# State-space mixer on table-quantised input, low-rank layer and block-sparse feed-forward

A Trainium2 kernel in raw Bass, and a series of changes to it. Each change is traced through the code, then its result is given.

The kernel runs eight groups of eight channel slots for each half of the tokens; SP loads weights, TensorE projects into PSUM, ScalarE applies activations and makes high parts, and VectorE does the convolution taps, scores, gating and low parts. The input is first quantised with a step size and zero point taken from a table: 31 masks `Relu(|x| - threshold)` from ScalarE steer predicated copies into `dsel` and `zsel` on VectorE. The first half's selection runs before the groups; the second half's 31 steps are spread over the slots of groups 1 to 6 and slot 0 of group 7, the `finish` group, whose eight slots also quantise one piece each. The mask buffers are `masks[0]` and `masks[1]`, the latter being the upper half of `acc`, which also holds the input columns. Explicit semaphores order the engines: `mask_done`, with `mask_free` in the first half and `mask_used` in the second, passes the masks, `x_in` and `x_again` count the column loads, and a low-rank layer and a feed-forward stage follow.

## The inputs

The reference program's inputs, by name, type and shape:

~~~text
x: float32 [32, 32, 512]
condB_thresholds: float32 [32]
condB_deltas: float32 [32]
condB_zeropoints: float32 [32]
itok_B_0_23: int32 [32]
L0_attn_in_proj_w: float32 [18560, 512]
L0_attn_conv_w: float32 [10240, 1, 4]
L0_attn_conv_b: float32 [10240]
L0_attn_dt_bias: float32 [128]
L0_attn_A_log: float32 [128]
L0_attn_D: float32 [128]
L0_attn_norm_w: float32 [8192]
L0_attn_out_w: float32 [512, 8192]
L0_cond2_W: float32 [512, 512]
L0_cond2_b: float32 [512]
L0_cond2_lora_As: float32 [32, 512, 16]
L0_cond2_lora_Bs: float32 [32, 16, 512]
L0_ffn_c1_w: float32 [16, 512]
L0_ffn_c2_w: float32 [1792, 16]
L0_ffn_w1: float32 [1792, 512]
L0_ffn_w2t: float32 [1792, 512]
~~~

## The kernel

This version passes the check below. Parts that the changes do not touch are left out, as marked.

~~~python
from contextlib import ExitStack
import concourse.bass as bass
from concourse import mybir
F32 = mybir.dt.float32
BF16 = mybir.dt.bfloat16
I32 = mybir.dt.int32
F32R = mybir.dt.float32r
ALU = mybir.AluOpType
ACT = mybir.ActivationFunctionType
AX = mybir.AxisListType
P = 128
B, L, HID = 32, 32, 512
TOK = B * L
TILES = TOK // P
HALF = TOK // 2
HT = TILES // 2
NB = P // L
K = HID // P
H, HP, NST, GROUPS, CK = 128, 64, 128, 8, 4
INTER = H * HP
GS = INTER // GROUPS
CTILES = INTER // P
SLOTS = CTILES // GROUPS
HEADS = 2
EPS = 1e-5
LEVELS = 32
NTH = 32
STEPS = NTH - 1
TABLE = NTH + 1
ROUND = 12582912.0
MASKED = -1e30
LORA = 32 * 16
LORA_SCALE = 2.0
FF, BLK, RANK = 1792, 32, 16
NCH = 2
FC = FF // NCH
FT = FC // P
FW = FC // 2
SEQ_HALF = HALF // L
PAR = HID
P_CW, P_CB, P_D, P_NW = PAR, PAR + CK, PAR + CK + 1, PAR + CK + 2
WO = PAR + CK + 3
BC_PAR = 2 * HID
WBC = 2 * HID + 2 * (CK + 1)
RING = 4
AHEAD = 2
PAIRS = SLOTS // 2
PH = 2 * HEADS
QSLOTS = (1, 3, 4, 5, 6)
def build(nc, x_rows, x_cols, th, deltas, zps, itok, w_raw, w_out, w_bc, w_dt, dt_bias, a_log,
          lora_a, lora_b, w2, b2, c1, c2, w1, w2t, out):
    with ExitStack() as ctx:
        def sb(name, shape, dt=F32):
            return ctx.enter_context(nc.sbuf_tensor(name, shape, dt))
        def sem(name):
            return ctx.enter_context(nc.semaphore(name))
        def wait(eng, s, value):
            if not isinstance(value, int) or value > 0:
                eng.wait_ge(s, value)
        ident = sb("ident", [P, P])
        neg_ident = sb("neg_ident", [P, P])
        ident16 = sb("ident16", [P, P], BF16)
        same_seq = sb("same_seq", [P, P])
        upto = sb("upto", [P, P])
        above = sb("above", [P, P])
        eye_pos = sb("eye_pos", [P, L])
        future = sb("future", [P, L])
# ... lines 68 to 72 left out
        acc = sb("acc", [P, TILES, HID])
        xh = sb("xh", [P, K, TOK], F32R)
        xl = sb("xl", [P, K, TOK], F32R)
        c1s = sb("c1s", [P, K, RANK])
        c1h, c1l = sb("c1h", [P, K, RANK], F32R), sb("c1l", [P, K, RANK], F32R)
        bl = sb("bl", [P, K])
        idx_i = sb("idx_i", [P, B], I32)
        idx_f = sb("idx_f", [P, B])
        pick = sb("pick", [P, K, B])
        tmpb = sb("tmpb", [P, B])
        mixer = ExitStack()
        def mx(name, shape, dt=F32):
            return mixer.enter_context(nc.sbuf_tensor(name, shape, dt))
        QN = K * HALF
        absx, dsel, zsel = mx("absx", [P, QN]), mx("dsel", [P, QN]), mx("zsel", [P, QN])
        masks = [mx("mask0", [P, QN])[:, :], acc[:, HT:TILES, :].rearrange("p t n -> p (t n)")]
        absx, dsel, zsel = absx[:, :], dsel[:, :], zsel[:, :]
        tabs = mx("tabs", [P, 3, TABLE])
        cell = mx("cell", [P, len(QSLOTS), 2])
        tneg = mx("tneg", [P, TABLE])
        tmin = mx("tmin", [P, 1])
        twork = mx("twork", [P, 2, NTH])
# ... lines 95 to 105 left out
        wbh, wbl = mx("wbh", [P, 2 * HID], F32R), mx("wbl", [P, 2 * HID], F32R)
        xc = mx("xc", [P, 2, HALF])
        xs = mx("xs", [P, 2, HALF])
        xt = mx("xt", [P, 2, HT, P])
        bct = mx("bct", [P, 2, HALF])
# ... lines 111 to 127 left out
        def dt_work():
            return ([t[:, :, :, :].rearrange("p j e i -> p (j e i)") for t in (m1, dec, ddt)]
                    + [sco[:, :], y2[:, :]])
# ... lines 131 to 137 left out
        x1T = linear.enter_context(nc.sbuf_tensor("x1T", [P, K, TOK], F32))
        la, lb, wl = (linear.enter_context(nc.sbuf_tensor(n, [P, K, HID], F32)) for n in ("la", "lb", "wl"))
        hm = linear.enter_context(nc.sbuf_tensor("hm", [P, K, HALF], F32))
# ... lines 141 to 144 left out
        stage = staging.enter_context(nc.sbuf_tensor("stage", [P, 2, FF], F32))
# ... lines 146 to 148 left out
        ps = {n: ctx.enter_context(nc.psum_tensor("ps_" + n, [P, 512], F32))
# ... lines 150 to 189 left out
        def run_groups(eng, body):
            body(0, 0)
            with eng.Fori(1, GROUPS - 1) as g:
                body(g, 0, quant=True)
            body(GROUPS - 1, 0, finish=True)
            body(GROUPS, 1)
            with eng.Fori(GROUPS + 1, 2 * GROUPS) as g:
                body(g, 1)
            body(2 * GROUPS, 2)
        def weights_at_rest(eng):
            for r in range(AHEAD):
                eng.wait_ge(raw_in[r], 16 * (2 * CTILES // 2 + 1))
                eng.wait_ge(wo_in[r], 16 * (2 * CTILES // RING + 1))
            eng.wait_ge(wbc_in, 16 * (2 * GROUPS + 1))
        def is_at(g, value):
            return isinstance(g, int) and g == value
        def seqs(ap):
            return ap.rearrange("p (b t) -> p b t", t=L)
        def piece(i):
            w = HALF // 2
            return i // 2, slice((i % 2) * w, (i % 2 + 1) * w)
        def quant_step(g, s):
            return len(QSLOTS) * (g - 1) + (QSLOTS.index(s) if s in QSLOTS else 0)
        @block.sync
        def _(sp):
            for i, t in enumerate((th, deltas, zps)):
                sp.dma_start(tabs[:, i, 0:NTH], t.partition_broadcast(P)).then_inc(tab_in, 16)
            xi = masks[1].rearrange("p (k t) -> p k t", k=K)
            sp.dma_start(xi, x_cols[:, :, 0:HALF]).then_inc(x_in, 16)
            sp.dma_start(wdt[:, :], w_dt).then_inc(dt_in, 16)
            sp.dma_start(bias_dt[:, :], dt_bias.partition_broadcast(P)).then_inc(dt_in, 16)
# ... lines 221 to 226 left out
            for dst, src in ((c1s[:, :, :], c1), (bl[:, :], b2), (idx_i[:, :], itok.partition_broadcast(P))):
                sp.dma_start(dst, src).then_inc(small_in, 16)
            sp.wait_ge(mask_used, 1)
            sp.dma_start(xi, x_cols[:, :, 0:HALF]).then_inc(x_again, 16)
            def group(g, half, quant=False, finish=False):
                if half == 2:
                    return
                d = g - half * GROUPS
                for s in range(SLOTS):
                    n = g * SLOTS + s
                    wait(sp, wl_done, n + 1)
                    sp.dma_start(wraw[:, s % 2, :], w_raw[d * SLOTS + s + AHEAD]).then_inc(raw_in[s % 2], 16)
                    wait(sp, y2_done, n - 1)
                    wait(sp, wol_done, n - 1)
                    r = (s + AHEAD) % RING
                    sp.dma_start(wo[:, r, :], w_out[d * SLOTS + s + AHEAD]).then_inc(wo_in[r], 16)
                    if s == 1:
                        sp.wait_ge(bc_act, 2 * (g + 1))
                        sp.wait_ge(wbl_done, g + 1)
                        sp.dma_start(wbc[:, :], w_bc[d + 1]).then_inc(wbc_in, 16)
                    if is_at(g, 0) and s == 2:
                        sp.wait_ge(xl_done, 1)
                        sp.dma_start(xi, x_cols[:, :, HALF:TOK]).then_inc(x_in, 16)
                    if finish and s == 0:
                        sp.wait_ge(mask_used, STEPS)
                        sp.dma_start(xi, x_cols[:, :, HALF:TOK]).then_inc(x_again, 16)
                    if is_at(g, GROUPS) and s == 0:
                        sp.wait_ge(q_done, 16)
                        sp.dma_start(acc[:, HT:TILES, :], x_rows[:, HT:TILES, :]).then_inc(acc_in, 16)
                    if s % 2 == 0:
                        sp.wait_ge(sco_done, g * PAIRS + s // 2 + 1)
                        wait(sp, y_done, n)
                        for q in range(NB):
                            rows = slice(q * L, (q + 1) * L)
                            sp.dma_start(bd[rows, q, :], sco[rows, :]).then_inc(bd_in, 16)
            run_groups(sp, group)
            sp.wait_ge(evac_done, 2 * GROUPS)
            sp.wait_ge(gsq_done, 2 * CTILES)
            weights_at_rest(sp)
            for dst, src in ((la, lora_a), (wl, w2), (lb, lora_b)):
                sp.dma_start(dst[:, :, :], src).then_inc(lin_in, 16)
            sp.dma_start(c2s[:, :], c2).then_inc(c2_in, 16)
            w2v = w2t.rearrange("p (c n) -> p c n", n=FF)
            for i in range(2 * K):
                if i >= 2:
                    sp.wait_ge(sl_done, i - 1)
                src = w1[:, i, :] if i < K else w2v[:, i - K, :]
                sp.dma_start(stage[:, i % 2, :], src).then_inc(stage_in[i % 2], 16)
            with sp.Fori(0, TILES) as t:
# ... lines 276 to 279 left out
        def _(pool):
# ... lines 281 to 287 left out
            pool.wait_ge(const_ones, 1)
            def select(dst, src, op, fill, base, pattern, cm, step):
                if step:
                    pool.wait_ge(const_sel, step)
                nc.gpsimd.affine_select(out=dst, in_=src, compare_op=op, fill=fill, base=base,
                                        pattern=pattern, channel_multiplier=cm).then_inc(const_sel, 1)
            o_, s_, u_, a_, i_ = [t[:, :].rearrange("p (q i) -> p q i", q=NB)
                                  for t in (ones, same_seq, upto, above, ident)]
            select(s_, o_, ALU.is_ge, 0.0, 0, [[-L, NB], [0, L]], 1, 0)
            select(s_, s_, ALU.is_ge, 0.0, L - 1, [[L, NB], [0, L]], -1, 1)
            select(u_, s_, ALU.is_ge, 0.0, 0, [[L, NB], [1, L]], -1, 2)
            select(i_, o_, ALU.is_equal, 0.0, 0, [[L, NB], [1, L]], -1, 3)
            select(a_, s_, ALU.is_gt, 0.0, 0, [[-L, NB], [-1, L]], 1, 4)
            pool.wait_ge(const_sel, 5)
            nc.gpsimd.tensor_scalar(neg_ident[:, :], ident[:, :], -1.0, None, ALU.mult).then_inc(const_done, 1)
            nc.gpsimd.tensor_copy(ident16[:, :], ident[:, :]).then_inc(const_done, 1)
            nc.gpsimd.memset(bd[:, :, :], 0.0).then_inc(const_done, 1)
            def root(g):
                pool.wait_ge(var_read, g)
                nc.gpsimd.tensor_tensor(r4[:, :], v4[:, :], half_neg[:, :], ALU.pow).then_inc(r_done, 1)
            def group(g, half, quant=False, finish=False):
                for s in range(SLOTS if half < 2 else 1):
                    n = g * SLOTS + s
                    if s % 2 == 0 and half < 2:
                        pool.wait_ge(grp_done, g + 1)
                        if s == 0 and is_at(g, 0):
# ... lines 314 to 337 left out
        def _(pe):
            def three(dst, terms, start=True, stop=True):
                for i, (sh, sl, mh, ml) in enumerate(terms):
                    pe.matmul(dst, sh, mh, start=(start and i == 0), stop=False)
                    pe.matmul(dst, sh, ml, start=False, stop=False)
                    mm = pe.matmul(dst, sl, mh, start=False, stop=(stop and i == len(terms) - 1))
                return mm
            def project(dst, hi, lo, half):
                tok = slice(half * HALF, (half + 1) * HALF)
                return three(dst[:, :], [(hi[:, k * P:(k + 1) * P], lo[:, k * P:(k + 1) * P],
                                          xh[:, k, tok], xl[:, k, tok]) for k in range(K)])
            def dt_projection(half):
                pe.wait_ge(wdl_done, 1)
                for j in range(HT):
                    at = (half * HT + j) * P
                    mm = three(pT[:, j * H:(j + 1) * H],
                               [(xh[:, k, at:at + P], xl[:, k, at:at + P], wdh[:, k * H:(k + 1) * H],
                                 wdl[:, k * H:(k + 1) * H]) for k in range(K)])
                mm.then_inc(dtp_done, 1)
            def running_sums(half):
                pe.wait_ge(dts_done, half + 1)
                pe.wait_ge(const_sel, 5)
                for j in range(HT):
                    mm = pe.matmul(pT[:, j * H:(j + 1) * H], upto[:, :], m1[:, :, :, :].rearrange(
                        "p j e i -> p (j e i)")[:, j * H:(j + 1) * H], start=True, stop=True)
                mm.then_inc(cum_mm, 1)
            def group(g, half, quant=False, finish=False):
                first = is_at(g, 0)
                new_half = first or is_at(g, GROUPS)
                if new_half:
                    pe.wait_ge(xl_done, 1 if first else 2)
                for s in range(SLOTS if half < 2 else 2):
                    n = g * SLOTS + s
# ... lines 371 to 374 left out
                    def b_proj():
                        pe.wait_ge(wbl_done, g + 1)
                        wait(pe, conv_done, SLOTS * g)
                        project(pX, wbh[:, 0:HID], wbl[:, 0:HID], half).then_inc(bc_proj, 1)
                    def c_proj():
                        wait(pe, gate_done, SLOTS * g)
                        project(pG, wbh[:, HID:2 * HID], wbl[:, HID:2 * HID], half).then_inc(bc_proj, 1)
                    def x_projection():
                        pe.wait_ge(wl_done, n + 1)
                        if s == 0:
                            pe.wait_ge(bc_conv, 2 * g + 1)
                        else:
                            pe.wait_ge(conv_done, n)
                        project(pX, wh[:, b0, 0:HID], wl_[:, b0, 0:HID], half).then_inc(x_proj, 1)
                    def gate_projection():
                        if s == 0:
                            pe.wait_ge(bc_conv, 2 * g + 2)
                        else:
                            pe.wait_ge(gate_done, n)
                        if s == 2:
                            wait(pe, var_read, g)
                        project(pG, wh[:, b0, HID:2 * HID], wl_[:, b0, HID:2 * HID], half).then_inc(g_proj, 1)
                    def turn_x():
                        pe.wait_ge(xs_done, n)
                        pe.wait_ge(exp_done, g * PAIRS + (s - 1) // 2 + 1 if s else g * PAIRS)
                        for j in range(HT):
                            mm = pe.transpose(pT[:, j * P:(j + 1) * P], xs[:, b1, j * P:(j + 1) * P], ident[:, :])
                        mm.then_inc(t_done, 1)
# ... lines 403 to 443 left out
                    def score_products():
                        pe.wait_ge(bc_act, 2 * (g + 1))
                        wait(pe, y2_done, SLOTS * g)
                        for j in range(HT):
                            mm = pe.matmul(pY[:, j * P:(j + 1) * P], bct[:, 0, j * P:(j + 1) * P],
                                           bct[:, 1, j * P:(j + 1) * P], start=True, stop=True)
                        mm.then_inc(cb_mm, 1)
                    def square_sums():
                        wait(pe, gacc_done, SLOTS * g)
                        if own:
                            pe.wait_ge(gate_done, n + 1)
                        for j in range(HT):
                            mm = pe.matmul(pG[:, j:j + 1], gacc[:, j * P:(j + 1) * P], ones[:, 0:1],
                                           start=True, stop=True)
                        mm.then_inc(v_done, 1)
# ... lines 459 to 538 left out
            def inter_and_h(t, c):
                for i, (bi, bh) in enumerate(((pX, pT), (pG, pY))):
                    at = slice(c * FC + i * FW, c * FC + (i + 1) * FW)
                    pe.matmul(bi[:, 0:FW], vt[:, :], c2s[:, at], start=True, stop=True)
                    mm = three(bh[:, 0:FW], [(uh[:, k, :], ul[:, k, :], w1h[:, k, at], w1l[:, k, at])
                                             for k in range(K)])
                mm.then_inc(f_ih, 1)
            def turn_h(c):
                for m in range(FT):
                    bank = (pO[1], pO[2])[m // 4]
                    mm = pe.transpose(bank[:, (m % 4) * P:(m % 4 + 1) * P], hsel[:, c, m * P:(m + 1) * P],
                                      ident[:, :])
                mm.then_inc(f_tr, 1)
            def ffn_out(c):
                return three(pO[3][:, :], [(hth[:, m, :], htl[:, m, :], w2h[:, c * FT + m, :], w2l[:, c * FT + m, :])
                                           for m in range(FT)], start=(c == 0), stop=(c == 1))
# ... lines 555 to 580 left out
        def _(act):
            act.wait_ge(sorted_done, 1)
            act.wait_ge(x_in, 16)
            nc.scalar.activation(absx, masks[1], ACT.Abs).then_inc(absx_done, 1)
            act.wait_ge(absx_done, 1)
            def mask(step, b):
                act.wait_ge(mask_free, step + 1)
                nc.scalar.activation(masks[b], absx, ACT.Relu,
                                     bias=tneg[:, bass.ds(step + 1, 1)]).then_inc(mask_done, 1)
            with act.Fori(0, STEPS // 2) as i:
                for b in range(2):
                    mask(2 * i + b, b)
            mask(STEPS - 1, 0)
            def high_part(dst, src):
                return nc.scalar.activation(dst, src, ACT.Copy)
# ... lines 596 to 602 left out
            act.wait_ge(q_done, 8)
            high_part(xh[:, :, 0:HALF], masks[0].rearrange("p (k t) -> p k t", k=K)).then_inc(xh_done, 8)
            zf, ef, uf, lf, wf = dt_work()
            def dt_functions(half):
                act.wait_ge(dtz_done, 2 * half + 1)
                nc.scalar.activation(ef, zf, ACT.Abs).then_inc(act_dt, 1)
                act.wait_ge(act_dt, 3 * half + 2)
                nc.scalar.activation(ef, ef, ACT.Exp, scale=-1.0).then_inc(act_dt, 1)
                act.wait_ge(dtz_done, 2 * half + 2)
                nc.scalar.activation(lf, uf, ACT.Ln).then_inc(act_dt, 1)
            def group(g, half, quant=False, finish=False):
                first = is_at(g, 0)
                for s in range(SLOTS if half < 2 else 1):
                    n = g * SLOTS + s
                    own = half < 2
                    lag1 = not (first and s < 1)
                    b0, b1, r1 = s % 2, (s - 1) % 2, (s - 1) % RING
                    def take_turned_x():
                        act.wait_ge(t_done, n)
                        nc.scalar.copy(xt[:, b1, :, :].rearrange("p j c -> p (j c)"), pT[:, :]).then_inc(xt_done, 1)
                    def out_weights():
                        if not (first and s < 3):
                            act.wait_ge(o_done, n - 2)
                        act.wait_ge(wo_in[r1], 16 * (2 * g + (s - 1) // RING + 1))
                        nc.scalar.activation(woh[:, b1, :], wo[:, r1, 0:HID], ACT.Copy,
                                             scale=wo[:, r1, P_NW:P_NW + 1]).then_inc(woh_done, 1)
                    if s == 0:
                        def bc_first_tap(i):
                            act.wait_ge(bc_proj, 2 * g + 1 + i)
                            wait(act, xs_done, SLOTS * g)
                            at = BC_PAR + i * (CK + 1) + CK - 1
                            nc.scalar.activation(xc[:, i, :], (pX, pG)[i][:, :], ACT.Copy,
                                                 scale=wbc[:, at:at + 1]).then_inc(bc_tap, 1)
# ... lines 636 to 639 left out
                        if own:
                            bc_first_tap(1)
                            for i in range(2):
                                act.wait_ge(bc_conv, 2 * g + 1 + i)
                                bias = wbc[:, BC_PAR + i * (CK + 1) + CK:BC_PAR + (i + 1) * (CK + 1)]
                                nc.scalar.activation(bct[:, i, :], xc[:, i, :], ACT.Silu, bias=bias).then_inc(bc_act, 1)
                        if own and (first or is_at(g, GROUPS)):
                            dt_functions(half)
                    if own:
# ... lines 649 to 658 left out
                    if own:
                        act.wait_ge(raw_in[(s + 1) % 2], 16 * (g * PAIRS + (s + 1) // 2 + 1))
                        wait(act, g_proj, n)
                        high_part(wh[:, (s + 1) % 2, :], wraw[:, (s + 1) % 2, :]).then_inc(wh_done, 1)
                    if own and s == SLOTS - 1:
                        act.wait_ge(wbc_in, 16 * (g + 2))
                        high_part(wbh[:, :], wbc[:, 0:2 * HID]).then_inc(wbh_done, 1)
                    if own:
                        act.wait_ge(conv_done, n + 1)
                        nc.scalar.activation(xs[:, b0, :], xc[:, b0, :], ACT.Silu,
                                             bias=wo[:, s % RING, P_CB:P_CB + 1]).then_inc(xs_done, 1)
                        act.wait_ge(g_proj, n + 1)
                        if not (first and s < 2):
                            act.wait_ge(g_done, n - 1)
                        nc.scalar.activation(gate[:, b0, :], pG[:, :], ACT.Silu).then_inc(gate_done, 1)
                    if own and s % 2 == 0:
                        act.wait_ge(d_done, g * PAIRS + s // 2 + 1)
                        nc.scalar.activation(dec[:, :, :, :].rearrange("p j e i -> p (j e i)"),
                                             pT[:, :], ACT.Exp).then_inc(exp_done, 1)
                    place = 0 if s == 0 else QSLOTS.index(s) + 1 if s in QSLOTS else len(QSLOTS)
                    if (quant and place < len(QSLOTS)) or (finish and s == 0):
                        step = len(QSLOTS) * (g - 1) + place
                        act.wait_ge(mask_used, step + (place == 0))
                        nc.scalar.activation(masks[place % 2], absx, ACT.Relu, bias=tneg[:, bass.ds(step + 1, 1)]
                                             ).then_inc(mask_done, 1)
                    if first and s == 4:
                        act.wait_ge(x_in, 32)
                        nc.scalar.activation(absx, masks[1], ACT.Abs).then_inc(absx_done, 1)
                    if lag1:
                        act.wait_ge(g_done, n)
                        nc.scalar.activation(gh[:, b1, :], gg[:, b1, :], ACT.Copy).then_inc(gh_done, 1)
                        if not (first and s < 2):
                            act.wait_ge(gacc_done, n - 1)
                        nc.scalar.activation(gsq[:, :], gg[:, b1, :], ACT.Square).then_inc(gsq_done, 1)
                    if finish:
                        k, w = piece(s)
                        act.wait_ge(q_done, 8 + s + 1)
                        high_part(xh[:, k, HALF + w.start:HALF + w.stop],
                                  masks[0].rearrange("p (k t) -> p k t", k=K)[:, k, w]).then_inc(xh_done, 1)
            run_groups(act, group)
            act.wait_ge(small_in, 48)
            high_part(c1h[:, :, :], c1s[:, :, :]).then_inc(act_chain, 1)
# ... lines 701 to 705 left out
            def split_high(i):
                act.wait_ge(stage_in[i % 2], 16 * (i // 2 + 1))
                dst = w1h[:, i, :] if i < K else w2h[:, :, :].rearrange("p m n -> p (m n)")[:, (i - K) * FF:(i - K + 1) * FF]
                high_part(dst, stage[:, i % 2, :]).then_inc(sh_done, 1)
            for h in range(2):
                tok = slice(h * HALF, (h + 1) * HALF)
                split_high(2 * h)
                for o in range(K):
                    act.wait_ge(e_u, K * h + o + 1)
                    nc.scalar.activation(xh[:, o, tok], pO[o][:, :], ACT.Identity, bias=bl[:, o:o + 1]).then_inc(e_uh, 1)
                split_high(2 * h + 1)
                act.wait_ge(e_v, h + 1)
# ... lines 718 to 722 left out
            def tile_input(t):
                wait(act, f_ih, NCH * t)
                at = bass.ds(t * P, P)
                nc.scalar.activation(uh[:, :, :], xh[:, :, at].bitcast(F32), ACT.Copy)
                nc.scalar.activation(ul[:, :, :], xl[:, :, at].bitcast(F32), ACT.Copy)
                nc.scalar.copy(vt[:, :], vT[:, at]).then_inc(f_ut, 1)
            def turned_high(count):
                act.wait_ge(f_tr, count)
                dst = hth[:, :, :].rearrange("p m c -> p (m c)")
                high_part(dst[:, 0:4 * P], pO[1][:, :])
                high_part(dst[:, 4 * P:FT * P], pO[2][:, 0:(FT - 4) * P]).then_inc(f_hh, 1)
# ... lines 734 to 741 left out
        def _(dve):
            chain = [0]
            def link(ins):
                chain[0] += 1
                ins.then_inc(dve_chain, 1)
                dve.wait_ge(dve_chain, chain[0])
            def low_part(dst, src, hi):
                return nc.vector.tensor_tensor(dst, src, hi.bitcast(F32), ALU.subtract)
            dve.wait_ge(tab_in, 48)
            link(nc.vector.memset(tneg[:, :], -3.0e38))
            link(nc.vector.tensor_scalar(twork[:, 0, :], tabs[:, 0, 0:NTH], -1.0, None, ALU.mult))
            for r in range(NTH // 8):
                link(nc.vector.max(out=tneg[:, 8 * r:8 * r + 8], in_=twork[:, r % 2, :]))
                if r < NTH // 8 - 1:
                    link(nc.vector.match_replace(out=twork[:, (r + 1) % 2, :], in_to_replace=tneg[:, 8 * r:8 * r + 8],
                                                 in_values=twork[:, r % 2, :], imm_value=-3.0e38))
            link(nc.vector.tensor_scalar(tmin[:, :], tneg[:, 0:1], -1.0, None, ALU.mult))
            nc.vector.memset(tabs[:, 1:3, NTH:TABLE], 0.0).then_inc(sorted_done, 1)
            dve.wait_ge(sorted_done, 1)
            def start_selection():
                nc.vector.tensor_copy(dsel, tabs[:, 1, 0:1].broadcast_to([P, QN]))
                nc.vector.tensor_copy(zsel, tabs[:, 2, 0:1].broadcast_to([P, QN]))
            def next_cell(step, b):
                nc.vector.tensor_copy(cell[:, b, :], tabs[:, 1:3, bass.ds(step + 1, 1)].rearrange("p a b -> p (a b)")
                                      ).then_inc(cell_done, 1)
            def select(values, part, b, mask):
                return nc.vector.copy_predicated(values, mask.bitcast(I32), cell[:, b, part:part + 1].broadcast_to([P, QN]))
            start_selection()
            nc.vector.tensor_copy(cell[:, 0, :], tabs[:, 1:3, 1]).then_inc(mask_free, 2)
            def front_step(step, b):
                dve.wait_ge(mask_done, step + 1)
                dve.wait_ge(mask_free, step + 2)
                if b:
                    dve.wait_ge(cell_done, step)
                next_cell(step + 1, 1 - b)
                select(dsel, 0, b, masks[b])
                select(zsel, 1, b, masks[b]).then_inc(mask_free, 1)
            with dve.Fori(0, STEPS // 2) as i:
                for b in range(2):
                    front_step(2 * i + b, b)
            front_step(STEPS - 1, 0)
            dve.wait_ge(mask_free, STEPS + 2)
            nc.vector.tensor_copy(cell[:, 0, :], tabs[:, 1:3, 1]).then_inc(mask_used, 1)
            dve.wait_ge(mask_used, 1)
            def quantise(q, x, a, d, z):
                link(nc.vector.reciprocal(q, d))
                link(nc.vector.tensor_tensor(q, q, x, ALU.mult))
                link(nc.vector.tensor_scalar(q, q, ROUND, ROUND, ALU.add, ALU.subtract))
                link(nc.vector.tensor_tensor(q, q, z, ALU.add))
                link(nc.vector.tensor_scalar(q, q, 0.0, float(LEVELS - 1), ALU.max, ALU.min))
                link(nc.vector.tensor_tensor(q, q, z, ALU.subtract))
                link(nc.vector.tensor_tensor(q, q, d, ALU.mult))
                return nc.vector.scalar_tensor_tensor(out=q, in0=a, scalar=tmin[:, :], in1=q,
                                                      op0=ALU.is_gt, op1=ALU.mult)
            dve.wait_ge(wdh_done, 1)
# ... lines 797 to 800 left out
            low_part(wl_[:, 0, :], wraw[:, 0, :], wh[:, 0, :]).then_inc(wl_done, 1)
            dve.wait_ge(x_again, 16)
            quantise(masks[0], masks[1], absx, dsel, zsel).then_inc(q_done, 8)
            dve.wait_ge(q_done, 8)
            dve.wait_ge(xh_done, 8)
            low_part(xl[:, :, 0:HALF], masks[0].rearrange("p (k t) -> p k t", k=K), xh[:, :, 0:HALF]).then_inc(xl_done, 1)
            dve.wait_ge(const_sel, 5)
            nc.vector.tensor_reduce(eye_pos[:, :], ident[:, :].rearrange("p (q i) -> p i q", q=NB), AX.X,
# ... lines 809 to 814 left out
            def dt_values(half):
                dve.wait_ge(dt_in, 48)
                dve.wait_ge(dtp_done, half + 1)
                th_ = lambda a: a.rearrange("p (t h) -> p t h", h=H)
                nc.vector.tensor_tensor(th_(zf), th_(pT[:, :]), bias_dt[:, :].unsqueeze(1).broadcast_to([P, HT, H]),
                                        ALU.add).then_inc(dtz_done, 1)
                dve.wait_ge(act_dt, 3 * half + 3)
# ... lines 822 to 832 left out
                nc.vector.scalar_tensor_tensor(out=th_(zf), in0=dts[:, :, :], scalar=-1.0,
                                               in1=exp_a[:, :].unsqueeze(1).broadcast_to([P, HT, H]),
                                               op0=ALU.mult, op1=ALU.mult).then_inc(dts_done, 1)
            def take_running_sums(half):
                dve.wait_ge(cum_mm, half + 1)
                nc.vector.tensor_copy(cum[:, :, :].rearrange("p t h -> p (t h)"), pT[:, :]).then_inc(cum_done, 1)
                dve.wait_ge(cum_done, half + 1)
            def taps(src, dst, w, s_step, step, done):
                src, d = seqs(src), seqs(dst)
                for k in range(1, CK):
                    if k > 1:
                        dve.wait_ge(s_step, step + k - 1)
                    ins = nc.vector.scalar_tensor_tensor(out=d[:, :, k:], in0=src[:, :, :L - k],
                                                         scalar=w[:, CK - 1 - k:CK - k], in1=d[:, :, k:],
# ... lines 847 to 850 left out
            def group(g, half, quant=False, finish=False):
# ... lines 852 to 863 left out
                def out_weights_low(s, n):
                    b1, r1 = (s - 1) % 2, (s - 1) % RING
                    dve.wait_ge(woh_done, n)
                    nc.vector.scalar_tensor_tensor(out=wol[:, b1, :], in0=wo[:, r1, 0:HID],
                                                   scalar=wo[:, r1, P_NW:P_NW + 1], in1=woh[:, b1, :].bitcast(F32),
                                                   op0=ALU.mult, op1=ALU.subtract).then_inc(wol_done, 1)
                def g_low(s, n):
                    b1 = (s - 1) % 2
                    dve.wait_ge(gh_done, n)
                    low_part(gl[:, b1, :], gg[:, b1, :], gh[:, b1, :]).then_inc(gl_done, 1)
# ... lines 874 to 885 left out
                if half == 2:
# ... lines 887 to 889 left out
                    scale_and_add()
                    return
                for s in range(SLOTS):
                    n = g * SLOTS + s
                    b0 = s % 2
                    def group_columns():
                        wait(dve, d_done, g * PAIRS)
                        heads = bass.ds((g - half * GROUPS) * 2 * SLOTS, 2 * SLOTS)
                        nc.vector.tensor_copy(cumg[:, :, :], cum[:, :, heads])
                        nc.vector.tensor_copy(dtg[:, :, :], dts[:, :, heads]).then_inc(grp_done, 1)
                        dve.wait_ge(grp_done, g + 1)
                    def scores():
                        pr = g * PAIRS + s // 2
                        dve.wait_ge(exp_done, pr + 1)
                        nc.vector.tensor_tensor(
                            ddt[:, :, :, :], dec[:, :, :, :],
                            dtg[:, :, HEADS * s:HEADS * s + PH].unsqueeze(3).broadcast_to([P, HT, PH, L]),
                            ALU.mult).then_inc(ddt_done, 1)
                        dve.wait_ge(ddt_done, pr + 1)
                        wait(dve, bd_in, 16 * NB * pr)
                        nc.vector.tensor_tensor(
                            sco[:, :].rearrange("p (j e i) -> p j e i", j=HT, e=PH), ddt[:, :, :, :],
                            cb[:, :, :].unsqueeze(2).broadcast_to([P, HT, PH, L]), ALU.mult).then_inc(sco_done, 1)
                    if s == 0:
                        if not new_half:
# ... lines 915 to 918 left out
                            taps((pX, pG)[i][:, :], xc[:, i, :], w, bc_step, 2 * (2 * g + i), bc_conv)
                        if not first:
                            y_and_gate(s, n)
                        if new_half:
                            dt_values(half)
                    if s == 2 and not first:
                        scale_and_add()
                    dve.wait_ge(tap_done, n + 1)
                    taps(pX[:, :], xc[:, b0, :], wo[:, s % RING, P_CW:P_CW + CK], conv_step, 2 * n, conv_done)
                    if not (first and s == 0):
                        out_weights_low(s, n)
                    dve.wait_ge(wh_done, n + 2)
                    low_part(wl_[:, 1 - b0, :], wraw[:, 1 - b0, :], wh[:, 1 - b0, :]).then_inc(wl_done, 1)
                    if s == SLOTS - 1:
                        dve.wait_ge(wbh_done, g + 2)
                        low_part(wbl[:, :], wbc[:, 0:2 * HID], wbh[:, :]).then_inc(wbl_done, 1)
                    if first and s == 6:
                        start_selection()
                    selecting = (quant and s in QSLOTS) or (finish and s == 0)
                    if selecting:
                        step, place = quant_step(g, s), QSLOTS.index(s) if s in QSLOTS else 0
                        dve.wait_ge(mask_done, STEPS + 1 + step)
                        dve.wait_ge(mask_used, step + 1)
                        dve.wait_ge(cell_done, STEPS + step)
                        next_cell(step + 1, (place + 1) % len(QSLOTS))
                        select(dsel, 0, place, masks[place % 2])
                    if s and s % 2 == 0:
                        scores()
                    if s > 0:
                        y_and_gate(s, n)
                    elif new_half:
                        take_running_sums(half)
                        group_columns()
                    if s == 0:
                        dve.wait_ge(cb_mm, g + 1)
                        for q in range(NB):
                            rows = slice(q * L, (q + 1) * L)
                            ins = nc.vector.tensor_copy(
                                cb[rows, :, :], pY[rows, :].rearrange("p (j c) -> p j c", j=HT)[:, :, q * L:(q + 1) * L])
                        ins.then_inc(cb_done, 1)
                        dve.wait_ge(cb_done, g + 1)
                        scores()
                    if selecting:
                        select(zsel, 1, place, masks[place % 2]).then_inc(mask_used, 1)
                    if finish:
                        k, w = piece(s)
                        if s == 0:
                            dve.wait_ge(x_again, 32)
                            dve.wait_ge(mask_used, STEPS + 1)
                        p4 = [a.rearrange("p (k t) -> p k t", k=K)[:, k, w] for a in (masks[0], masks[1], absx, dsel, zsel)]
                        quantise(*p4).then_inc(q_done, 1)
                    if not (first and s < 1):
                        g_low(s, n)
                    if finish:
                        dve.wait_ge(xh_done, 8 + s + 1)
                        at = slice(HALF + w.start, HALF + w.stop)
                        ins = low_part(xl[:, k, at], p4[0], xh[:, k, at])
                        if s == SLOTS - 1:
                            ins.then_inc(xl_done, 1)
            run_groups(dve, group)
            dve.wait_ge(small_in, 48)
            dve.wait_ge(const_ones, 7)
            dve.wait_ge(act_chain, 1)
            link(low_part(c1l[:, :, :], c1s[:, :, :], c1h[:, :, :]))
            link(nc.vector.tensor_copy(idx_f[:, :], idx_i[:, :]))
            for k in range(K):
# ... lines 985 to 989 left out
            def split_low(i):
                dve.wait_ge(sh_done, i + 1)
                flat = w2l[:, :, :].rearrange("p m n -> p (m n)"), w2h[:, :, :].rearrange("p m n -> p (m n)")
                at = slice((i - K) * FF, (i - K + 1) * FF)
                dst, hi = (w1l[:, i, :], w1h[:, i, :]) if i < K else (flat[0][:, at], flat[1][:, at])
                low_part(dst, stage[:, i % 2, :], hi).then_inc(sl_done, 1)
            for h in range(2):
                tok = slice(h * HALF, (h + 1) * HALF)
                if h:
                    dve.wait_ge(e_u, K)
                for m in range(K):
                    dve.wait_ge(e_h, K * h + m + 1)
                    nc.vector.tensor_tensor(
                        seqs(hm[:, m, :]), seqs((pX, pG, pT, pY)[m][:, :]),
                        pick[:, m, h * SEQ_HALF:(h + 1) * SEQ_HALF].unsqueeze(2).broadcast_to([P, SEQ_HALF, L]),
                        ALU.mult).then_inc(e_hm, 1)
                split_low(2 * h)
# ... lines 1007 to 1014 left out
            NBK, HBK = FC // BLK, FW // BLK
            def choose(n, c):
# ... lines 1017 to 1022 left out
                for i in range(2):
                    ins = nc.vector.tensor_tensor(
                        eq[:, i * HBK:(i + 1) * HBK, :], iv[i],
                        bmax[:, i * HBK:(i + 1) * HBK].unsqueeze(2).broadcast_to([P, HBK, BLK]), ALU.is_ge)
                ins.then_inc(f_eq, 1)
                dve.wait_ge(f_eq, 3 * n + 1)
# ... lines 1029 to 1032 left out
                nc.vector.tensor_tensor(eq[:, :, :], eq[:, :, :],
                                        best[:, :].unsqueeze(2).broadcast_to([P, NBK, BLK]), ALU.is_equal).then_inc(f_eq, 1)
                dve.wait_ge(f_eq, 3 * n + 3)
                chosen = eq[:, :, :].rearrange("p n k -> p (n k)")
# ... lines 1037 to 1041 left out
            def turned_low(count):
                dve.wait_ge(f_hh, count)
                dst, hi = (a[:, :, :].rearrange("p m c -> p (m c)") for a in (htl, hth))
                low_part(dst[:, 0:4 * P], pO[1][:, :], hi[:, 0:4 * P])
                low_part(dst[:, 4 * P:FT * P], pO[2][:, 0:(FT - 4) * P], hi[:, 4 * P:FT * P]).then_inc(f_hl, 1)
            def add_up(t, tile):
                dve.wait_ge(f_o, t)
                a = acc[:, tile, :].rearrange("p a n -> p (a n)")
                nc.vector.tensor_tensor(a, pO[3][:, :], a, ALU.add).then_inc(f_out, 1)
# ... lines 1051 to 1061 left out
_ORDER = ["x_rows", "x_cols", "th", "deltas", "zps", "itok", "w_raw", "w_out", "w_bc", "w_dt", "dt_bias", "a_log",
          "lora_a", "lora_b", "w2", "b2", "c1", "c2", "w1", "w2t"]
def _layout(np, i):
    def cols(w):
        return np.ascontiguousarray(w.T.reshape(K, P, w.shape[0]).transpose(1, 0, 2))
    def tiles(w):
        m = w.shape[0] // P
        return w.reshape(m, P, K, P).transpose(0, 3, 2, 1).reshape(m, P, K * P)
    def again(a, n):
        return np.concatenate([a, a[:n]], axis=0)
# ... lines 1072 to 1104 left out
def kernel(**inputs):
# ... lines 1106 to 1111 left out
    for name in _ORDER:
        a = np.ascontiguousarray(laid[name])
        arrays[f"in_{name}"] = a
        args.append(nc.dram_tensor(f"in_{name}", a.shape, mybir.dt.from_np(a.dtype), kind="ExternalInput").ap())
    args.append(nc.dram_tensor("out_0", (TILES, P, HID), F32, kind="ExternalOutput").ap())
# ... lines 1117 to 1120 left out
~~~

## The check

Each version is built for the chip and then run in the instruction-level simulator with its race detector on. The run must end, and the outputs must be finite and agree with the reference within bounds. A version can fail by a data race (a PSUM bank conflict among them), a semaphore race, a deadlock, NaN or inf, wrong values, a read of memory that it has not written, or a refusal by the build. The simulator fills memory that was never written with NaN and refuses most reads of bytes that still belong to an earlier tile.

## Change 1, to the kernel above

~~~diff
--- before.py
+++ after.py
@@ -675,11 +675,10 @@
                         act.wait_ge(d_done, g * PAIRS + s // 2 + 1)
                         nc.scalar.activation(dec[:, :, :, :].rearrange("p j e i -> p (j e i)"),
                                              pT[:, :], ACT.Exp).then_inc(exp_done, 1)
-                    place = 0 if s == 0 else QSLOTS.index(s) + 1 if s in QSLOTS else len(QSLOTS)
-                    if (quant and place < len(QSLOTS)) or (finish and s == 0):
-                        step = len(QSLOTS) * (g - 1) + place
-                        act.wait_ge(mask_used, step + (place == 0))
-                        nc.scalar.activation(masks[place % 2], absx, ACT.Relu, bias=tneg[:, bass.ds(step + 1, 1)]
+                    if (quant and s in QSLOTS) or (finish and s == 0):
+                        step = quant_step(g, s)
+                        act.wait_ge(mask_used, step + 1)
+                        nc.scalar.activation(masks[0], absx, ACT.Relu, bias=tneg[:, bass.ds(step + 1, 1)]
                                              ).then_inc(mask_done, 1)
                     if first and s == 4:
                         act.wait_ge(x_in, 32)
~~~

For the second token half, ScalarE now writes every mask into `masks[0]`, in the slot that consumes it, after waiting for `mask_used` at `step + 1`. Two things are to be checked: whether each `select` on VectorE reads the buffer that ScalarE filled for that step, and whether the `mask_used` and `mask_done` waits of one slot can both be met in the order the engines issue them.

With `QSLOTS` at `(1, 3, 4, 5, 6)`, VectorE's `place` runs from 0 to 4 over those slots, and both its selections read `masks[place % 2]`. ScalarE takes the same step from `quant_step(g, s)` but writes `masks[0]` every time. The buffers agree at places 0, 2 and 4 and differ at places 1 and 3, which are slots 3 and 5. There VectorE reads `masks[1]`, where SP put `x_cols[:, :, HALF:TOK]` in group 0 and where ScalarE writes no second-half mask any more. The predicate is then the bits of x itself, so a positive x of any size counts as above the threshold.

The waits can be met. ScalarE first passes `act.wait_ge(conv_done, n + 1)`, so VectorE has already issued the previous selection, which brings `mask_used` to `step + 1`. The mask precedes `act.wait_ge(g_done, n)`, so `mask_done` follows.

Twelve steps thus test the wrong data. The last is step 28, which gives every positive x table entry 29. Steps 29 and 30 change only larger values, so smaller positive ones are quantised with the wrong step size and zero point.

Verdict: it gives wrong values.

Result: the version gave wrong values.

~~~text
output 0 (32, 32, 512): relative error 6.341e-01 (under 2e-2 is asked for); farthest at (30, 12, 438): -4.986721992492676 for 4.306657314300537
~~~

## Change 2, to the kernel above

~~~diff
--- before.py
+++ after.py
@@ -963,7 +963,7 @@
                     if finish:
                         k, w = piece(s)
                         if s == 0:
-                            dve.wait_ge(x_again, 32)
+                            dve.wait_ge(x_in, 32)
                             dve.wait_ge(mask_used, STEPS + 1)
                         p4 = [a.rearrange("p (k t) -> p k t", k=K)[:, k, w] for a in (masks[0], masks[1], absx, dsel, zsel)]
                         quantise(*p4).then_inc(q_done, 1)
~~~

Before the `finish` group's first `quantise`, VectorE now waits for `x_in` at 32 where it waited for `x_again` at 32. Two things are to be checked: whether `masks[1]` holds the second-half columns of `x_cols` when `quantise` reads it, and whether the waits left on VectorE order those reads after every write of `masks[1]` by ScalarE and by DMA.

ScalarE writes the masks of odd `place` into `masks[1]`, the last being place 3 of group 6, step 28. These overwrite the second-half columns that SP loaded in group 0. SP therefore loads them again in slot 0 of the `finish` group, after `sp.wait_ge(mask_used, STEPS)`, and that load takes `x_again` from 16 to 32. `x_in` gets 16 from the first-half load and 16 from the load in group 0, and ScalarE already waits for 32 in slot 4 of that group. The new wait is met seven groups before the reload is issued.

ScalarE's step 28 write is ordered, because VectorE waited on `mask_done` for it. `dve.wait_ge(mask_used, STEPS + 1)` counts VectorE's own selections and says nothing of the DMA. VectorE's only wait on `x_again` is for 16, before the first half is quantised. The Trainium skill, "DMA: Bandwidth & Descriptors", states that only the full increment shows that all data has landed. So `link(nc.vector.tensor_tensor(q, q, x, ALU.mult))` reads `masks[1]`, the upper half of `acc`, unordered against the 1 MiB reload that writes it.

Verdict: it fails with a data race.

Result: the version failed with a data race.

~~~text
RaceCondition: Single-core race (core 0)
READ(acc) without proper synchronization with prior op WRITE(acc) that updates x_again to 32, but this READ only waited on x_again >= 16. The prior op is SDMA packets on HWDGE queue of SP (qSPDynamicHW) engines 0,1,2,3,4,5,6,7,8,9,10,11,12,13,14,15 (#251 on engine 0).
Prior Instruction I-318 :  SP DMACopy wait:S[mask_used]>=31 out=[dt.float32@acc_set+2048:[[4096, 128], [512, 4], [1, 512]]] in=[dt.float32@in_x_cols_set+512:[[1024, 512], [1, 1], [1, 512]]] queue=qSPDynamicHW mode=Copy oob_is_err=True cce_op=AluOpType.bypass single_packet=False ant_dge_precooked=False  update:S[x_again]+=16
[cut]
~~~

## Change 3, to the kernel above

~~~diff
--- before.py
+++ after.py
@@ -46,7 +46,7 @@
 AHEAD = 2
 PAIRS = SLOTS // 2
 PH = 2 * HEADS
-QSLOTS = (1, 3, 4, 5, 6)
+QSLOTS = (1, 3, 4, 5, 7)
 def build(nc, x_rows, x_cols, th, deltas, zps, itok, w_raw, w_out, w_bc, w_dt, dt_bias, a_log,
           lora_a, lora_b, w2, b2, c1, c2, w1, w2t, out):
     with ExitStack() as ctx:
@@ -247,9 +247,6 @@
                     if is_at(g, 0) and s == 2:
                         sp.wait_ge(xl_done, 1)
                         sp.dma_start(xi, x_cols[:, :, HALF:TOK]).then_inc(x_in, 16)
-                    if finish and s == 0:
-                        sp.wait_ge(mask_used, STEPS)
-                        sp.dma_start(xi, x_cols[:, :, HALF:TOK]).then_inc(x_again, 16)
                     if is_at(g, GROUPS) and s == 0:
                         sp.wait_ge(q_done, 16)
                         sp.dma_start(acc[:, HT:TILES, :], x_rows[:, HT:TILES, :]).then_inc(acc_in, 16)
@@ -675,11 +672,10 @@
                         act.wait_ge(d_done, g * PAIRS + s // 2 + 1)
                         nc.scalar.activation(dec[:, :, :, :].rearrange("p j e i -> p (j e i)"),
                                              pT[:, :], ACT.Exp).then_inc(exp_done, 1)
-                    place = 0 if s == 0 else QSLOTS.index(s) + 1 if s in QSLOTS else len(QSLOTS)
-                    if (quant and place < len(QSLOTS)) or (finish and s == 0):
-                        step = len(QSLOTS) * (g - 1) + place
-                        act.wait_ge(mask_used, step + (place == 0))
-                        nc.scalar.activation(masks[place % 2], absx, ACT.Relu, bias=tneg[:, bass.ds(step + 1, 1)]
+                    if (quant and s in QSLOTS) or (finish and s == 0):
+                        step = quant_step(g, s)
+                        act.wait_ge(mask_used, step + 1)
+                        nc.scalar.activation(masks[0], absx, ACT.Relu, bias=tneg[:, bass.ds(step + 1, 1)]
                                              ).then_inc(mask_done, 1)
                     if first and s == 4:
                         act.wait_ge(x_in, 32)
@@ -764,8 +760,10 @@
             def next_cell(step, b):
                 nc.vector.tensor_copy(cell[:, b, :], tabs[:, 1:3, bass.ds(step + 1, 1)].rearrange("p a b -> p (a b)")
                                       ).then_inc(cell_done, 1)
-            def select(values, part, b, mask):
-                return nc.vector.copy_predicated(values, mask.bitcast(I32), cell[:, b, part:part + 1].broadcast_to([P, QN]))
+            def select_values(b, mask):
+                m = mask.bitcast(I32)
+                nc.vector.copy_predicated(dsel, m, cell[:, b, 0:1].broadcast_to([P, QN]))
+                return nc.vector.copy_predicated(zsel, m, cell[:, b, 1:2].broadcast_to([P, QN]))
             start_selection()
             nc.vector.tensor_copy(cell[:, 0, :], tabs[:, 1:3, 1]).then_inc(mask_free, 2)
             def front_step(step, b):
@@ -774,8 +772,7 @@
                 if b:
                     dve.wait_ge(cell_done, step)
                 next_cell(step + 1, 1 - b)
-                select(dsel, 0, b, masks[b])
-                select(zsel, 1, b, masks[b]).then_inc(mask_free, 1)
+                select_values(b, masks[b]).then_inc(mask_free, 1)
             with dve.Fori(0, STEPS // 2) as i:
                 for b in range(2):
                     front_step(2 * i + b, b)
@@ -934,14 +931,6 @@
                         low_part(wbl[:, :], wbc[:, 0:2 * HID], wbh[:, :]).then_inc(wbl_done, 1)
                     if first and s == 6:
                         start_selection()
-                    selecting = (quant and s in QSLOTS) or (finish and s == 0)
-                    if selecting:
-                        step, place = quant_step(g, s), QSLOTS.index(s) if s in QSLOTS else 0
-                        dve.wait_ge(mask_done, STEPS + 1 + step)
-                        dve.wait_ge(mask_used, step + 1)
-                        dve.wait_ge(cell_done, STEPS + step)
-                        next_cell(step + 1, (place + 1) % len(QSLOTS))
-                        select(dsel, 0, place, masks[place % 2])
                     if s and s % 2 == 0:
                         scores()
                     if s > 0:
@@ -958,12 +947,17 @@
                         ins.then_inc(cb_done, 1)
                         dve.wait_ge(cb_done, g + 1)
                         scores()
-                    if selecting:
-                        select(zsel, 1, place, masks[place % 2]).then_inc(mask_used, 1)
+                    if (quant and s in QSLOTS) or (finish and s == 0):
+                        step, b = quant_step(g, s), QSLOTS.index(s) if s in QSLOTS else 0
+                        dve.wait_ge(mask_done, STEPS + 1 + step)
+                        dve.wait_ge(mask_used, step + 1)
+                        dve.wait_ge(cell_done, STEPS + step)
+                        next_cell(step + 1, (b + 1) % len(QSLOTS))
+                        select_values(b, masks[0]).then_inc(mask_used, 1)
                     if finish:
                         k, w = piece(s)
                         if s == 0:
-                            dve.wait_ge(x_again, 32)
+                            dve.wait_ge(x_in, 32)
                             dve.wait_ge(mask_used, STEPS + 1)
                         p4 = [a.rearrange("p (k t) -> p k t", k=K)[:, k, w] for a in (masks[0], masks[1], absx, dsel, zsel)]
                         quantise(*p4).then_inc(q_done, 1)
~~~

Second-half masks now use `masks[0]` alone, both selections sit together in `select_values`, the second-half `x_again` reload is dropped, and the last `QSLOTS` entry becomes 7. Two things are to be checked: whether `masks[1]` keeps the columns counted by `x_in` until the last `quantise`, and whether each rewrite of `masks[0]` follows its last reader through `mask_used` without a circular wait.

SP fills `masks[1]` with `x_cols[:, :, HALF:TOK]` in slot 2 of group 0, after `xl_done` shows that the first half no longer needs it. That load brings `x_in` from 16 to 32. Every second-half mask now goes to `masks[0]`, and `x_rows` is loaded over the columns only after `q_done` reaches 16, that is, 8 plus the eight pieces. `dve.wait_ge(x_in, 32)` therefore covers the load that `quantise` reads, and no wait for 32 on `x_again` is left.

In `masks[0]`, the selection of step k raises `mask_used` to k + 2, and ScalarE waits for `step + 1`, the end of the previous selection. Before step 0 the last reader on VectorE is the first half's `low_part` into `xl`, which is issued ahead of the taps that `conv_done` counts. The increment sits on the `zsel` copy, behind `dsel` on VectorE, a strict FIFO by the Trainium skill, "PSUM — Partial Sum Buffer". ScalarE reaches this wait after `conv_done` of its own slot, so VectorE has already issued that selection. Its mask precedes `act.wait_ge(g_done, n)`, while VectorE's `scores()` needs from ScalarE only the earlier `exp_done`. No circle forms. Steps 0 to 29 fill six groups, step 30 is `finish`, and `mask_used` at 32 guards `quantise`.

Verdict: it passes the check.

Result: the version passed the check.

## Change 4, on top of change 3

~~~diff
--- before.py
+++ after.py
@@ -46,7 +46,7 @@
 AHEAD = 2
 PAIRS = SLOTS // 2
 PH = 2 * HEADS
-QSLOTS = (1, 3, 4, 5, 7)
+QSLOTS = (1, 3, 4, 5, 6)
 def build(nc, x_rows, x_cols, th, deltas, zps, itok, w_raw, w_out, w_bc, w_dt, dt_bias, a_log,
           lora_a, lora_b, w2, b2, c1, c2, w1, w2t, out):
     with ExitStack() as ctx:
~~~

The fifth selection step of each middle group moves from slot 7 to slot 6, on ScalarE and VectorE alike. Two things are to be checked: whether ScalarE's `mask_used` wait in slot 6 can be met before VectorE needs anything ScalarE issues later, and whether `quant_step` still gives both engines the same unbroken sequence of steps up to the one in the `finish` group.

In slot 6 ScalarE's order is `xs` after `act.wait_ge(conv_done, n + 1)`, the gate, the `dec` exponential since 6 is even, the mask, then `act.wait_ge(g_done, n)`. The mask waits for `mask_used` at `step + 1`, which is 5(g-1) + 5, raised by the `zsel` copy of slot 5. VectorE issues the taps of slot 6 after that copy, so once `conv_done` has passed, the copy is already issued and needs nothing further from ScalarE. In the same slot VectorE's `scores()` asks for `exp_done`, issued before the mask, and the wait ahead of `select_values` then asks for `mask_done`, issued before ScalarE waits on `g_done`. Neither engine waits for something behind the other's wait.

`quant_step` is called with the same g and s on both engines. Slots 1, 3, 4, 5 and 6 give indices 0 to 4, so groups 1 to 6 cover steps 0 to 29, and slot 0 of `finish` gives 5 * 6 + 0 = 30. The `mask_done` waits run from 32 to 62 and `mask_used` ends at 32, the value asked for before `quantise`. The cell index 4 wraps to 0, which `finish` reads.

Verdict: it passes the check.

Result: the version passed the check.
